# Attention pipeline reordering across engines, first-expert weight split moved from GpSimd to ScalarE/VectorE, and per-batch release of the down-projection accumulators

A Trainium2 kernel in raw Bass, reviewed for correctness before it was run.

## The reference

~~~python
import numpy as np
import jax
import jax.numpy as jnp
def _softmax(x, axis=-1):
    return jax.nn.softmax(x, axis=axis)
def _gelu(x):
    return jax.nn.gelu(x, approximate=True)
def _silu(x):
    return jax.nn.silu(x)
def _sigmoid(x):
    return jax.nn.sigmoid(x)
def _layernorm(x, axis=-1, eps=1e-05):
    m = jnp.mean(x, axis=axis, keepdims=True)
    v = jnp.var(x, axis=axis, keepdims=True)
    return (x - m) / jnp.sqrt(v + eps)
def _scatter_add(tgt, idx, src, axis=0):
    return tgt.at[idx].add(src)
def _segment_sum(src, seg, n):
    return jax.ops.segment_sum(src, seg, n)
kernel_name = 'mk_cond_resid_d2_seqx_r4_89a3e4'
def setup_inputs(seed: int=0):
    np.random.seed(seed)
    _w = jnp.asarray
    def _rec_inputs():
        import jax
        import jax.numpy as jnp
        _rk = jax.random.key(seed)
        x = 7.22e-05 + 1 * jax.random.normal(jax.random.fold_in(_rk, 1), (8, 256, 256), jnp.float32)
        _lenS = 256 - jax.random.randint(jax.random.fold_in(_rk, 7), (8,), 0, max(1, 256 // 4) + 1, jnp.int32)
        _lenS2 = 256 - jax.random.randint(jax.random.fold_in(_rk, 8), (8,), 0, max(1, 256 // 4) + 1, jnp.int32)
        fside_BxSxS_0 = 4.13588e-05 + 0.999923 * jax.random.normal(jax.random.fold_in(_rk, 11), (8, 256, 256), jnp.float32)
        itok_B_0_5 = jax.random.randint(jax.random.fold_in(_rk, 12), (8,), 0, 6, jnp.int32)
        fside_Bx8_0 = jax.random.uniform(jax.random.fold_in(_rk, 13), (8, 8), jnp.float32, 0.0, 0.556406)
        condB_sharedgateprob = jax.random.uniform(jax.random.fold_in(_rk, 14), (8,), jnp.float32, 0.0, 0.794948)
        return (x, fside_BxSxS_0, itok_B_0_5, fside_Bx8_0, condB_sharedgateprob)
    x, fside_BxSxS_0, itok_B_0_5, fside_Bx8_0, condB_sharedgateprob = _rec_inputs()
    def _L0_cond_setup():
        import jax, jax.numpy as jnp
        import numpy as np
        B, S, D = (8, 256, 256)
        NUM_STAGES = 6
        key = jax.random.key(seed)
        k1, k2, k3, k4, k5 = jax.random.split(key, 5)
        return {'query': jax.random.normal(k1, (B, S, D), dtype=jnp.float32), 'key': jax.random.normal(k2, (B, S, D), dtype=jnp.float32), 'value': jax.random.normal(k3, (B, S, D), dtype=jnp.float32), 'braak_embed': jax.random.normal(k4, (NUM_STAGES, D), dtype=jnp.float32), 'braak_stages': jax.random.randint(k5, (B,), 0, NUM_STAGES, dtype=jnp.int64)}
    _L0_cond_all = _L0_cond_setup()
    _L0_cond_in = {k: v for k, v in _L0_cond_all.items() if k in ('braak_embed',)}
    del _L0_cond_all
    def _L1_cond_setup():
        import jax, jax.numpy as jnp
        import numpy as np
        E, B, S, D, F = (8, 2, 256, 256, 1024)
        key = jax.random.key(seed)
        ks = jax.random.split(key, 9)
        sc_d = 1.0 / np.sqrt(D)
        sc_f = 1.0 / np.sqrt(F)
        hidden_states = jax.random.normal(ks[0], (B, S, D), dtype=jnp.float32)
        gating_probs = jax.nn.softmax(jax.random.normal(ks[1], (B, E), dtype=jnp.float32), axis=-1)
        shared_gate_prob = jax.nn.sigmoid(jax.random.normal(ks[2], (B, 1), dtype=jnp.float32))
        Wg = jax.random.normal(ks[3], (E, D, F), dtype=jnp.float32) * sc_d
        Wu = jax.random.normal(ks[4], (E, D, F), dtype=jnp.float32) * sc_d
        Wd = jax.random.normal(ks[5], (E, F, D), dtype=jnp.float32) * sc_f
        Sg = jax.random.normal(ks[6], (D, F), dtype=jnp.float32) * sc_d
        Su = jax.random.normal(ks[7], (D, F), dtype=jnp.float32) * sc_d
        Sd = jax.random.normal(ks[8], (F, D), dtype=jnp.float32) * sc_f
        return {'hidden_states': hidden_states, 'gating_probs': gating_probs, 'shared_gate_prob': shared_gate_prob, 'Wg': Wg, 'Wu': Wu, 'Wd': Wd, 'Sg': Sg, 'Su': Su, 'Sd': Sd}
    _L1_cond_all = _L1_cond_setup()
    _L1_cond_in = {k: v for k, v in _L1_cond_all.items() if k in ('Wg', 'Wu', 'Wd', 'Sg', 'Su', 'Sd')}
    del _L1_cond_all
    return {'x': x, 'fside_BxSxS_0': fside_BxSxS_0, 'itok_B_0_5': itok_B_0_5, 'fside_Bx8_0': fside_Bx8_0, 'condB_sharedgateprob': condB_sharedgateprob, 'L0_cond_braak_embed': _L0_cond_in['braak_embed'], 'L1_cond_Wg': _L1_cond_in['Wg'], 'L1_cond_Wu': _L1_cond_in['Wu'], 'L1_cond_Wd': _L1_cond_in['Wd'], 'L1_cond_Sg': _L1_cond_in['Sg'], 'L1_cond_Su': _L1_cond_in['Su'], 'L1_cond_Sd': _L1_cond_in['Sd']}
def reference(x, fside_BxSxS_0, itok_B_0_5, fside_Bx8_0, condB_sharedgateprob, L0_cond_braak_embed, L1_cond_Wg, L1_cond_Wu, L1_cond_Wd, L1_cond_Sg, L1_cond_Su, L1_cond_Sd):
    import jax
    import jax.numpy as jnp
    def _L0_cond_ref(query, key, value, braak_embed, braak_stages):
        import jax, jax.numpy as jnp
        import numpy as np
        B, S, D = (8, 256, 256)
        NUM_STAGES = 6
        bias = braak_embed[braak_stages][..., None]
        q = query + bias
        attn = jnp.einsum('bsd,btd->bst', q, key)
        attn = jax.nn.softmax(attn, axis=-1)
        return jnp.einsum('bst,btd->bsd', attn, value)
    def _L1_cond_ref(hidden_states, gating_probs, shared_gate_prob, Wg, Wu, Wd, Sg, Su, Sd):
        import jax, jax.numpy as jnp
        import numpy as np
        E, B, S, D, F = (8, 2, 256, 256, 1024)
        h = hidden_states
        g = jnp.einsum('bsd,edf->ebsf', h, Wg)
        u = jnp.einsum('bsd,edf->ebsf', h, Wu)
        expert_outs = jnp.einsum('ebsf,efd->ebsd', jax.nn.silu(g) * u, Wd)
        expert_output = jnp.einsum('be,ebsd->bsd', gating_probs, expert_outs)
        shared = jnp.einsum('bsf,fd->bsd', jax.nn.silu(h @ Sg) * (h @ Su), Sd)
        sg = shared_gate_prob[:, :, None]
        return (1.0 - sg) * expert_output + sg * shared
    x = x + _L0_cond_ref(x, fside_BxSxS_0, fside_BxSxS_0, L0_cond_braak_embed, itok_B_0_5)
    x = x + _L1_cond_ref(x, fside_Bx8_0, condB_sharedgateprob[:, None], L1_cond_Wg, L1_cond_Wu, L1_cond_Wd, L1_cond_Sg, L1_cond_Su, L1_cond_Sd)
    return x
_drawn_inputs = setup_inputs
def setup_inputs(seed=0):
    import zlib
    import numpy as np
    out = dict(_drawn_inputs(seed))
    spreads = {}
    factors = {}
    for name, (base, spread) in spreads.items():
        noise = np.random.default_rng([zlib.crc32(name.encode()), seed]).standard_normal(out[name].shape)
        drawn = base * np.exp(spread * noise) if base else spread * noise
        out[name] = jnp.asarray(drawn.astype(out[name].dtype))
    for name, factor in factors.items():
        out[name] = (out[name] * factor).astype(out[name].dtype)
    return out
~~~

## The kernel before

This version passed the check below.

~~~python
from contextlib import ExitStack
import concourse.bass as bass
from concourse import mybir
P = 128
F32 = mybir.dt.float32
F32R = mybir.dt.float32r
I32 = mybir.dt.int32
ALU = mybir.AluOpType
ACT = mybir.ActivationFunctionType
AX_X = mybir.AxisListType.X
def build(nc, x, key, stage, gating, shared_gate, embed, wg, wu, wd, sg, su, sd, out):
    B, S, D = x.shape
    E, _, F = wg.shape
    STAGES = embed.shape[0]
    DT = D // P
    ST = S // P
    FT = F // P
    BLK = 512
    BPB = BLK // S
    NB = B * S // BLK
    STEPS = NB * FT
    LAG = 2
    LAST = STEPS - FT
    assert D == 2 * P and S == 2 * P and NB == 4 and FT == 8 and B % 2 == 0
    with ExitStack() as ctx:
        def sb(name, shape, dt=F32):
            return ctx.enter_context(nc.sbuf_tensor(name, shape, dt))
        def sem(name):
            return ctx.enter_context(nc.semaphore(name))
        ident = sb("ident", [P, P])
        xn = [sb(f"xn{i}", [P, ST, D]) for i in range(2)]
        kn = [sb(f"kn{i}", [P, ST, D]) for i in range(2)]
        vn = [sb(f"vn{i}", [P, ST, D]) for i in range(2)]
        bias = sb("bias", [P, B, S])
        stage_sb = sb("stage_sb", [1, B], I32)
        qT = [sb(f"qT{i}", [P, DT, S]) for i in range(2)]
        kT = [sb(f"kT{i}", [P, DT, S]) for i in range(2)]
        probs = [sb(f"probs{i}", [P, ST, S]) for i in range(2)]
        probsT = sb("probsT", [P, ST, S])
        row_max = sb("row_max", [P, 2, ST])
        neg_max = sb("neg_max", [P, 2, ST])
        row_sum = sb("row_sum", [P, 2, ST])
        row_inv = sb("row_inv", [P, 2, ST])
        acc = sb("acc", [P, DT, B * S])
        x1hi = sb("x1hi", [P, DT, B * S], F32R)
        x1lo = sb("x1lo", [P, DT, B * S], F32R)
        gate_bc = sb("gate_bc", [P, B * E])
        shared_bc = sb("shared_bc", [P, B])
        unshared = sb("unshared", [P, B])
        coef = sb("coef", [P, (E + 1) * B])
        up_in = sb("up_in", [P, 2 * DT, F])
        down_in = sb("down_in", [P, FT, D])
        up_hi = sb("up_hi", [P, 2 * DT, F], F32R)
        up_lo = sb("up_lo", [P, 2 * DT, F], F32R)
        down_hi = sb("down_hi", [P, FT, D], F32R)
        down_lo = sb("down_lo", [P, FT, D], F32R)
        silu = [sb(f"silu{i}", [P, BLK]) for i in range(2)]
        h = [sb(f"h{i}", [P, BLK]) for i in range(2)]
        h_hi = [sb(f"h_hi{i}", [P, BLK], F32R) for i in range(2)]
        h_lo = [sb(f"h_lo{i}", [P, BLK], F32R) for i in range(2)]
        y = [sb(f"y{i}", [P, 2, D]) for i in range(2 * NB)]
        bank = [ctx.enter_context(nc.psum_tensor(f"bank{i}", [P, 512], F32)) for i in range(8)]
        xT_ps, g_ps = bank[0:2], bank[0:2]
        kT_ps, u_ps = bank[2:4], bank[2:4]
        s_ps, probsT_ps, attn_ps = bank[4:6], bank[6], bank[7]
        down_ps = [bank[4:6], bank[6:8]]
        ident_zeroed = sem("ident_zeroed")
        ident_ready = sem("ident_ready")
        stage_loaded = sem("stage_loaded")
        first_bias_loaded = [sem(f"first_bias_loaded{i}") for i in range(2)]
        bias_loaded = sem("bias_loaded")
        x_loaded = [sem(f"x_loaded{i}") for i in range(2)]
        k_loaded = [sem(f"k_loaded{i}") for i in range(2)]
        v_loaded = [sem(f"v_loaded{i}") for i in range(2)]
        gates_loaded = sem("gates_loaded")
        unshared_ready = sem("unshared_ready")
        coef_ready = sem("coef_ready")
        xT_done = sem("xT_done")
        kT_done = sem("kT_done")
        xT_copied = sem("xT_copied")
        kT_copied = sem("kT_copied")
        q_ready = sem("q_ready")
        scores_done = sem("scores_done")
        max_ready = sem("max_ready")
        neg_ready = sem("neg_ready")
        exp_done = sem("exp_done")
        inv_ready = sem("inv_ready")
        probs_ready = sem("probs_ready")
        probsT_done = sem("probsT_done")
        probsT_copied = sem("probsT_copied")
        attn_done = sem("attn_done")
        x1_ready = sem("x1_ready")
        x1hi_ready = sem("x1hi_ready")
        x1lo_ready = sem("x1lo_ready")
        w_loaded = sem("w_loaded")
        w_hi_ready = sem("w_hi_ready")
        w_ready = sem("w_ready")
        g_done = sem("g_done")
        u_done = sem("u_done")
        silu_done = sem("silu_done")
        h_done = sem("h_done")
        h_hi_ready = sem("h_hi_ready")
        h_ready = sem("h_ready")
        down_done = sem("down_done")
        down_free = sem("down_free")
        out_T_done = sem("out_T_done")
        y_ready = sem("y_ready")
        y_stored = sem("y_stored")
        UP_LOADS = 3 * 16
        def cols(b, n=1):
            return bass.ds(b * S, n * S)
        def w_tile(up, down, f):
            return up[:, :, f * P:(f + 1) * P], down[:, f, :]
        block = ctx.enter_context(nc.Block())
        @block.sync
        def _(sp):
            def load_rows(dst, src, b, loaded):
                sp.dma_start(dst, src[bass.ds(b, 1)].rearrange("o (t p) d -> p (o t) d", p=P)).then_inc(loaded, 16)
            sp.dma_start(stage_sb[:, :], stage.rearrange("(o b) -> o b", o=1)).then_inc(stage_loaded, 16)
            for b in range(2):
                load_rows(xn[b][:, :, :], x, b, x_loaded[b])
                load_rows(kn[b][:, :, :], key, b, k_loaded[b])
            sp.wait_ge(stage_loaded, 16)
            for b in range(B):
                row = sp.value_load(stage_sb[0:1, b:b + 1], min_val=0, max_val=STAGES - 1)
                sp.dma_start(bias[:, b, :], embed[bass.ds(row, 1), :].partition_broadcast(P)).then_inc(
                    first_bias_loaded[b] if b < 2 else bias_loaded, 16)
                if b < 2:
                    load_rows(vn[b][:, :, :], key, b, v_loaded[b])
            sp.dma_start(gate_bc[:, :], gating.rearrange("(o b) e -> o (b e)", o=1).partition_broadcast(P)).then_inc(gates_loaded, 16)
            sp.dma_start(shared_bc[:, :], shared_gate.rearrange("(o b) -> o b", o=1).partition_broadcast(P)).then_inc(gates_loaded, 16)
            def load_xk(b, slot):
                sp.wait_ge(xT_done, b - 1)
                load_rows(xn[slot][:, :, :], x, b, x_loaded[slot])
                sp.wait_ge(kT_done, b - 1)
                load_rows(kn[slot][:, :, :], key, b, k_loaded[slot])
            def load_v(b, slot):
                sp.wait_ge(attn_done, b - 1)
                load_rows(vn[slot][:, :, :], key, b, v_loaded[slot])
            load_xk(2, 0)
            with sp.Fori(2, B - 3, 2) as b:
                for i in range(2):
                    load_v(b + i, i)
                    load_xk(b + i + 1, (i + 1) % 2)
            load_v(B - 2, 0)
            load_xk(B - 1, 1)
            load_v(B - 1, 1)
            def load_expert(g_src, u_src, d_src, e):
                sp.wait_ge(w_ready, e * FT)
                sp.dma_start(up_in[:, 0:DT, :], g_src).then_inc(w_loaded, 16)
                sp.dma_start(up_in[:, DT:2 * DT, :], u_src).then_inc(w_loaded, 16)
                sp.dma_start(down_in[:, :, :], d_src).then_inc(w_loaded, 16)
            with sp.Fori(1, E) as e:
                load_expert(wg[bass.ds(e, 1)].rearrange("o (t p) f -> p (o t) f", p=P),
                            wu[bass.ds(e, 1)].rearrange("o (t p) f -> p (o t) f", p=P),
                            wd[bass.ds(e, 1)].rearrange("o (t p) d -> p (o t) d", p=P), e)
            load_expert(sg.rearrange("(t p) f -> p t f", p=P), su.rearrange("(t p) f -> p t f", p=P),
                        sd.rearrange("(t p) d -> p t d", p=P), E)
            rows = out.rearrange("b s d -> (b s) d").rearrange("(n t p) d -> n p t d", t=2, p=P)
            for n in range(2 * NB):
                sp.wait_ge(y_ready, n + 1)
                sp.dma_start(rows[n], y[n][:, :, :]).then_inc(y_stored, 16)
            sp.wait_ge(y_stored, 2 * NB * 16)
        @block.tensor
        def _(pe):
            def transpose_xk(b, slot):
                pe.wait_ge(x_loaded[slot], 16 * (b // 2) + 16)
                for d in range(DT):
                    for t in range(ST):
                        last = pe.transpose(xT_ps[slot][:, d * S + t * P:d * S + (t + 1) * P],
                                            xn[slot][:, t, d * P:(d + 1) * P], ident[:, :])
                last.then_inc(xT_done, 1)
                pe.wait_ge(k_loaded[slot], 16 * (b // 2) + 16)
                for d in range(DT):
                    for t in range(ST):
                        last = pe.transpose(kT_ps[slot][:, d * S + t * P:d * S + (t + 1) * P],
                                            kn[slot][:, t, d * P:(d + 1) * P], ident[:, :])
                last.then_inc(kT_done, 1)
            def scores(b, slot):
                pe.wait_ge(q_ready, b + 1)
                pe.wait_ge(kT_copied, b + 1)
                for t in range(ST):
                    for d in range(DT):
                        last = pe.matmul(s_ps[slot][:, t * S:(t + 1) * S], qT[slot][:, d, t * P:(t + 1) * P],
                                         kT[slot][:, d, :], start=(d == 0), stop=(d == DT - 1))
                last.then_inc(scores_done, 1)
            def transpose_probs(b, slot):
                pe.wait_ge(probs_ready, b + 1)
                for k in range(ST):
                    for t in range(ST):
                        last = pe.transpose(probsT_ps[:, k * S + t * P:k * S + (t + 1) * P],
                                            probs[slot][:, t, k * P:(k + 1) * P], ident[:, :])
                last.then_inc(probsT_done, 1)
            def attend(b, slot):
                pe.wait_ge(v_loaded[slot], 16 * (b // 2) + 16)
                pe.wait_ge(probsT_copied, b + 1)
                for d in range(DT):
                    for k in range(ST):
                        last = pe.matmul(attn_ps[:, d * S:(d + 1) * S], vn[slot][:, k, d * P:(d + 1) * P],
                                         probsT[:, k, :], start=(k == 0), stop=(k == ST - 1))
                last.then_inc(attn_done, 1)
            def up(j):
                n, f = j // FT % NB, j % FT
                for ps, at, done in ((g_ps, 0, g_done), (u_ps, DT, u_done)):
                    k = 0
                    for w, a in ((up_hi, x1lo), (up_hi, x1hi), (up_lo, x1hi)):
                        for d in range(DT):
                            last = pe.matmul(ps[j % 2][:, :], w[:, at + d, f * P:(f + 1) * P],
                                             a[:, d, n * BLK:(n + 1) * BLK], start=(k == 0), stop=(k == 3 * DT - 1))
                            k += 1
                    last.then_inc(done, 1)
            def down(j):
                n, f = j // FT % NB, j % FT
                for d in range(DT):
                    for k, (w, a) in enumerate(((down_hi, h_lo), (down_hi, h_hi), (down_lo, h_hi))):
                        last = pe.matmul(down_ps[n % 2][d][:, :], w[:, f, d * P:(d + 1) * P], a[j % 2][:, :],
                                         start=(f == 0 and k == 0), stop=(f == FT - 1 and k == 2))
                last.then_inc(down_done, 1)
            def expert_steps(e, last):
                for j in range(STEPS):
                    a = j + LAG
                    if a < STEPS or not last:
                        pe.wait_ge(h_done, e * STEPS + a - 1)
                        if a < FT:
                            pe.wait_ge(w_ready, e * FT + a + 1)
                        if a >= STEPS:
                            pe.wait_ge(w_ready, e * FT + FT + a - STEPS + 1)
                        if a % FT == 0:
                            pe.wait_ge(x1lo_ready, BPB * (a // FT % NB + 1))
                        up(a)
                    pe.wait_ge(h_ready, e * STEPS + j + 1)
                    if j % FT == 0:
                        pe.wait_ge(down_free, e * NB + j // FT + 1)
                        if last and j // FT >= 2:
                            pe.wait_ge(y_ready, 2 * (j // FT - 1))
                    down(j)
                    if last and j >= FT and j % FT == LAG:
                        transpose_out(j // FT - 1)
                if last:
                    transpose_out(NB - 1)
            def transpose_out(n):
                pe.wait_ge(down_free, E * NB + n + 3)
                for half in range(2):
                    for t in range(2):
                        for d in range(DT):
                            c = n * BLK + (2 * half + t) * P
                            last = pe.transpose(down_ps[n % 2][half][:, t * D + d * P:t * D + (d + 1) * P],
                                                acc[:, d, c:c + P], ident[:, :])
                    last.then_inc(out_T_done, 1)
            pe.wait_ge(ident_ready, 1)
            transpose_xk(0, 0)
            scores(0, 0)
            transpose_xk(1, 1)
            with pe.Fori(1, B - 2, 2) as b:
                for i in range(2):
                    slot = (1 + i) % 2
                    transpose_probs(b + (i - 1), 1 - slot)
                    scores(b + i, slot)
                    attend(b + (i - 1), 1 - slot)
                    transpose_xk(b + (i + 1), 1 - slot)
            transpose_probs(B - 2, 0)
            scores(B - 1, 1)
            attend(B - 2, 0)
            pe.wait_ge(w_ready, 1)
            pe.wait_ge(x1lo_ready, BPB)
            up(0)
            transpose_probs(B - 1, 1)
            pe.wait_ge(w_ready, 2)
            up(1)
            attend(B - 1, 1)
            with pe.Fori(0, E) as e:
                expert_steps(e, False)
            expert_steps(E, True)
        @block.scalar
        def _(act):
            act.dma_start(up_in[:, 0:DT, :], wg[0].rearrange("(t p) f -> p t f", p=P)).then_inc(w_loaded, 16)
            act.dma_start(up_in[:, DT:2 * DT, :], wu[0].rearrange("(t p) f -> p t f", p=P)).then_inc(w_loaded, 16)
            act.dma_start(down_in[:, :, :], wd[0].rearrange("(t p) d -> p t d", p=P)).then_inc(w_loaded, 16)
            def copy_xk(b, slot):
                act.wait_ge(xT_done, b + 1)
                act.copy(acc[:, :, cols(b)], xT_ps[slot][:, :].rearrange("p (d s) -> p d s", d=DT)).then_inc(xT_copied, 1)
                act.wait_ge(kT_done, b + 1)
                act.copy(kT[slot][:, :, :], kT_ps[slot][:, :].rearrange("p (d s) -> p d s", d=DT)).then_inc(kT_copied, 1)
            def exponentials(b, slot):
                act.wait_ge(neg_ready, b + 1)
                for t in range(ST):
                    last = act.activation(probs[slot][:, t, :], s_ps[slot][:, t * S:(t + 1) * S], ACT.Exp,
                                          bias=neg_max[:, slot, t:t + 1], accum_out=row_sum[:, slot, t:t + 1])
                last.then_inc(exp_done, 1)
            def copy_probsT(b):
                act.wait_ge(probsT_done, b + 1)
                act.copy(probsT[:, :, :], probsT_ps[:, :].rearrange("p (k s) -> p k s", k=ST)).then_inc(probsT_copied, 1)
            def x1_high(b):
                act.wait_ge(x1_ready, b + 1)
                act.copy(x1hi[:, :, cols(b)], acc[:, :, cols(b)]).then_inc(x1hi_ready, 1)
            def gate(t, j):
                act.wait_ge(g_done, t + 1)
                act.activation(silu[j % 2][:, :], g_ps[j % 2][:, :], ACT.Silu).then_inc(silu_done, 1)
            def weights_high(e, f):
                act.wait_ge(w_loaded, (e + 2) * UP_LOADS)
                act.wait_ge(down_done, e * STEPS + LAST + f + 1)
                (up_s, down_s), (up_d, down_d) = w_tile(up_in, down_in, f), w_tile(up_hi, down_hi, f)
                act.copy(up_d, up_s)
                act.copy(down_d, down_s).then_inc(w_hi_ready, 1)
            copy_xk(0, 0)
            exponentials(0, 0)
            copy_xk(1, 1)
            with act.Fori(1, B - 2, 2) as b:
                for i in range(2):
                    slot = (1 + i) % 2
                    copy_probsT(b + (i - 1))
                    exponentials(b + i, slot)
                    copy_xk(b + (i + 1), 1 - slot)
                    x1_high(b + (i - 1))
            copy_probsT(B - 2)
            exponentials(B - 1, 1)
            x1_high(B - 2)
            copy_probsT(B - 1)
            gate(0, 0)
            gate(1, 1)
            x1_high(B - 1)
            with act.Fori(0, E) as e:
                for j in range(STEPS):
                    gate(e * STEPS + j + LAG, j + LAG)
                    if j >= LAST:
                        weights_high(e, j - LAST)
            for j in range(STEPS):
                if j + LAG < STEPS:
                    gate(E * STEPS + j + LAG, j + LAG)
                if j > FT and j % FT == LAG:
                    n = j // FT - 1
                    for half in range(2):
                        act.wait_ge(out_T_done, 2 * n + half + 1)
                        act.copy(y[2 * n + half][:, :, :],
                                 down_ps[n % 2][half][:, :].rearrange("p (t d) -> p t d", t=2)).then_inc(y_ready, 1)
            for half in range(2):
                act.wait_ge(out_T_done, 2 * NB - 1 + half)
                act.copy(y[2 * NB - 2 + half][:, :, :],
                         down_ps[(NB - 1) % 2][half][:, :].rearrange("p (t d) -> p t d", t=2)).then_inc(y_ready, 1)
        @block.vector
        def _(dve):
            def queries(b, slot):
                dve.wait_ge(xT_copied, b + 1)
                if isinstance(b, int):
                    dve.wait_ge(first_bias_loaded[b], 16)
                else:
                    dve.wait_ge(bias_loaded, 16 * (B - 2))
                dve.tensor_tensor(qT[slot][:, :, :], acc[:, :, cols(b)],
                                  bias[:, bass.ds(b, 1), :].broadcast_to([P, DT, S]), ALU.add).then_inc(q_ready, 1)
            def maxima(b, slot):
                dve.wait_ge(scores_done, b + 1)
                dve.tensor_reduce(row_max[:, slot, :], s_ps[slot][:, :].rearrange("p (t s) -> p t s", t=ST),
                                  AX_X, ALU.max).then_inc(max_ready, 1)
                dve.wait_ge(max_ready, b + 1)
                dve.tensor_scalar(neg_max[:, slot, :], row_max[:, slot, :], -1.0, None, ALU.mult).then_inc(neg_ready, 1)
            def normalise(b, slot):
                dve.wait_ge(exp_done, b + 1)
                dve.reciprocal(row_inv[:, slot, :], row_sum[:, slot, :]).then_inc(inv_ready, 1)
                dve.wait_ge(inv_ready, b + 1)
                for t in range(ST):
                    last = dve.tensor_scalar(probs[slot][:, t, :], probs[slot][:, t, :],
                                             row_inv[:, slot, t:t + 1], None, ALU.mult)
                last.then_inc(probs_ready, 1)
            def residual(b):
                dve.wait_ge(attn_done, b + 1)
                return dve.tensor_tensor(acc[:, :, cols(b)], attn_ps[:, :].rearrange("p (d s) -> p d s", d=DT),
                                         acc[:, :, cols(b)], ALU.add).then_inc(x1_ready, 1)
            def hidden(t, j):
                dve.wait_ge(silu_done, t + 1)
                dve.wait_ge(u_done, t + 1)
                dve.tensor_tensor(h[j % 2][:, :], u_ps[j % 2][:, :], silu[j % 2][:, :], ALU.mult).then_inc(h_done, 1)
                dve.wait_ge(h_done, t + 1)
                if j >= LAG:
                    dve.wait_ge(down_done, t - 1)
                dve.tensor_copy(h_hi[j % 2][:, :], h[j % 2][:, :]).then_inc(h_hi_ready, 1)
                dve.wait_ge(h_hi_ready, t + 1)
                dve.tensor_tensor(h_lo[j % 2][:, :], h[j % 2][:, :], h_hi[j % 2][:, :].bitcast(F32),
                                  ALU.subtract).then_inc(h_ready, 1)
            def take_block(e, n):
                dve.wait_ge(down_done, e * STEPS + (n + 1) * FT)
                for i in range(BPB):
                    b = BPB * n + i
                    for d in range(DT):
                        last = dve.scalar_tensor_tensor(acc[:, d, b * S:(b + 1) * S], down_ps[n % 2][d][:, i * S:(i + 1) * S],
                                                        coef[:, bass.ds(e * B + b, 1)], acc[:, d, b * S:(b + 1) * S],
                                                        ALU.mult, ALU.add)
                last.then_inc(down_free, 1)
            def weights_low(e, f):
                dve.wait_ge(w_hi_ready, (e + 1) * FT + f + 1)
                up_s, down_s = w_tile(up_in, down_in, f)
                up_h, down_h = w_tile(up_hi, down_hi, f)
                up_l, down_l = w_tile(up_lo, down_lo, f)
                dve.tensor_tensor(up_l, up_s, up_h.bitcast(F32), ALU.subtract)
                dve.tensor_tensor(down_l, down_s, down_h.bitcast(F32), ALU.subtract).then_inc(w_ready, 1)
            queries(0, 0)
            maxima(0, 0)
            normalise(0, 0)
            queries(1, 1)
            with dve.Fori(1, B - 2, 2) as b:
                for i in range(2):
                    slot = (1 + i) % 2
                    maxima(b + i, slot)
                    normalise(b + i, slot)
                    residual(b + (i - 1))
                    queries(b + (i + 1), 1 - slot)
            maxima(B - 1, 1)
            normalise(B - 1, 1)
            residual(B - 2)
            hidden(0, 0)
            residual(B - 1)
            dve.wait_ge(x1_ready, B)
            dve.tensor_copy(row_max[:, 0, :], row_max[:, 1, :]).then_inc(down_free, 2)
            hidden(1, 1)
            dve.wait_ge(coef_ready, 2)
            with dve.Fori(0, E) as e:
                for j in range(STEPS):
                    hidden(e * STEPS + j + LAG, j + LAG)
                    if j >= LAST:
                        weights_low(e, j - LAST)
                    if j % FT == FT - 1:
                        take_block(e, j // FT)
            for j in range(STEPS):
                if j + LAG < STEPS:
                    hidden(E * STEPS + j + LAG, j + LAG)
                if j % FT == FT - 1:
                    take_block(E, j // FT)
        @block.gpsimd
        def _(pool):
            pool.memset(ident[:, :], 0.0).then_inc(ident_zeroed, 1)
            pool.wait_ge(ident_zeroed, 1)
            pool.affine_select(out=ident[:, :], in_=ident[:, :], compare_op=ALU.not_equal, fill=1.0, base=0,
                               pattern=[[-1, P]], channel_multiplier=1).then_inc(ident_ready, 1)
            pool.wait_ge(gates_loaded, 32)
            pool.tensor_scalar(unshared[:, :], shared_bc[:, :], -1.0, 1.0, ALU.mult, ALU.add).then_inc(unshared_ready, 1)
            pool.tensor_copy(coef[:, E * B:(E + 1) * B], shared_bc[:, :]).then_inc(coef_ready, 1)
            pool.wait_ge(unshared_ready, 1)
            pool.tensor_tensor(coef[:, 0:E * B].rearrange("p (e b) -> p e b", e=E),
                               gate_bc[:, :].rearrange("p (b e) -> p e b", b=B),
                               unshared[:, :].rearrange("p (o b) -> p o b", o=1).broadcast_to([P, E, B]),
                               ALU.mult).then_inc(coef_ready, 1)
            def x1_low(b):
                pool.wait_ge(x1hi_ready, b + 1)
                pool.tensor_tensor(x1lo[:, :, cols(b)], acc[:, :, cols(b)], x1hi[:, :, cols(b)].bitcast(F32),
                                   ALU.subtract).then_inc(x1lo_ready, 1)
            def split_first(f):
                up_s, down_s = w_tile(up_in, down_in, f)
                up_h, down_h = w_tile(up_hi, down_hi, f)
                up_l, down_l = w_tile(up_lo, down_lo, f)
                pool.tensor_copy(up_h, up_s)
                pool.tensor_copy(down_h, down_s).then_inc(w_hi_ready, 1)
                pool.wait_ge(w_hi_ready, f + 1)
                pool.tensor_tensor(up_l, up_s, up_h.bitcast(F32), ALU.subtract)
                pool.tensor_tensor(down_l, down_s, down_h.bitcast(F32), ALU.subtract).then_inc(w_ready, 1)
            pool.wait_ge(w_loaded, UP_LOADS)
            for f in range(FT):
                split_first(f)
                x1_low(f)
_INS = ["x", "fside_BxSxS_0", "itok_B_0_5", "fside_Bx8_0", "condB_sharedgateprob", "L0_cond_braak_embed",
        "L1_cond_Wg", "L1_cond_Wu", "L1_cond_Wd", "L1_cond_Sg", "L1_cond_Su", "L1_cond_Sd"]
def kernel(**inputs):
    import numpy as np
    import concourse.bacc as bacc
    from concourse.bass_utils import run_bass_kernel_spmd
    nc = bacc.Bacc("TRN2", target_bir_lowering=False, num_devices=1)
    arrays, args = {}, []
    for name in _INS:
        a = np.ascontiguousarray(inputs[name])
        arrays[f"in_{name}"] = a
        args.append(nc.dram_tensor(f"in_{name}", a.shape, mybir.dt.from_np(a.dtype), kind="ExternalInput").ap())
    out = nc.dram_tensor("out", inputs["x"].shape, F32, kind="ExternalOutput").ap()
    build(nc, *args, out)
    r = run_bass_kernel_spmd(nc, [arrays], core_ids=[0])
    return r.results[0]["out"]
~~~

## The change

The change shortens the attention phase and the handover to the experts. Each batch's x/key transposes, copies and query adds are issued earlier. The first expert's hi/lo weight split and the x1 low parts move off GpSimd, so ScalarE and VectorE do them inside the attention loop. `down_free` now counts batches rather than blocks, so that the final output transposes can begin on the first half of a block as soon as its batch has been accumulated. The initial stage load and the expert-0 weight loads are rearranged on the ScalarE queue to let the first x and key rows through first.

~~~diff
--- before.py
+++ after.py
@@ -109,18 +109,18 @@
         UP_LOADS = 3 * 16
         def cols(b, n=1):
             return bass.ds(b * S, n * S)
         def w_tile(up, down, f):
-            return up[:, :, f * P:(f + 1) * P], down[:, f, :]
+            return up[:, :, bass.ds(f * P, P)], down[:, bass.ds(f, 1), :]
         block = ctx.enter_context(nc.Block())
         @block.sync
         def _(sp):
             def load_rows(dst, src, b, loaded):
                 sp.dma_start(dst, src[bass.ds(b, 1)].rearrange("o (t p) d -> p (o t) d", p=P)).then_inc(loaded, 16)
-            sp.dma_start(stage_sb[:, :], stage.rearrange("(o b) -> o b", o=1)).then_inc(stage_loaded, 16)
-            for b in range(2):
-                load_rows(xn[b][:, :, :], x, b, x_loaded[b])
-                load_rows(kn[b][:, :, :], key, b, k_loaded[b])
+            load_rows(xn[0][:, :, :], x, 0, x_loaded[0])
+            load_rows(kn[0][:, :, :], key, 0, k_loaded[0])
+            load_rows(xn[1][:, :, :], x, 1, x_loaded[1])
+            load_rows(kn[1][:, :, :], key, 1, k_loaded[1])
             sp.wait_ge(stage_loaded, 16)
             for b in range(B):
                 row = sp.value_load(stage_sb[0:1, b:b + 1], min_val=0, max_val=STAGES - 1)
                 sp.dma_start(bias[:, b, :], embed[bass.ds(row, 1), :].partition_broadcast(P)).then_inc(
@@ -193,22 +193,23 @@
                 last.then_inc(probsT_done, 1)
             def attend(b, slot):
                 pe.wait_ge(v_loaded[slot], 16 * (b // 2) + 16)
                 pe.wait_ge(probsT_copied, b + 1)
+                if not (isinstance(b, int) and b == 0):
+                    pe.wait_ge(x1_ready, b)
                 for d in range(DT):
                     for k in range(ST):
                         last = pe.matmul(attn_ps[:, d * S:(d + 1) * S], vn[slot][:, k, d * P:(d + 1) * P],
                                          probsT[:, k, :], start=(k == 0), stop=(k == ST - 1))
                 last.then_inc(attn_done, 1)
             def up(j):
                 n, f = j // FT % NB, j % FT
                 for ps, at, done in ((g_ps, 0, g_done), (u_ps, DT, u_done)):
-                    k = 0
-                    for w, a in ((up_hi, x1lo), (up_hi, x1hi), (up_lo, x1hi)):
-                        for d in range(DT):
+                    for d in range(DT):
+                        for k, (w, a) in enumerate(((up_hi, x1lo), (up_hi, x1hi), (up_lo, x1hi))):
                             last = pe.matmul(ps[j % 2][:, :], w[:, at + d, f * P:(f + 1) * P],
-                                             a[:, d, n * BLK:(n + 1) * BLK], start=(k == 0), stop=(k == 3 * DT - 1))
-                            k += 1
+                                             a[:, d, n * BLK:(n + 1) * BLK],
+                                             start=(d == 0 and k == 0), stop=(d == DT - 1 and k == 2))
                     last.then_inc(done, 1)
             def down(j):
                 n, f = j // FT % NB, j % FT
                 for d in range(DT):
@@ -229,19 +230,19 @@
                             pe.wait_ge(x1lo_ready, BPB * (a // FT % NB + 1))
                         up(a)
                     pe.wait_ge(h_ready, e * STEPS + j + 1)
                     if j % FT == 0:
-                        pe.wait_ge(down_free, e * NB + j // FT + 1)
+                        pe.wait_ge(down_free, e * B + BPB * (j // FT + 1))
                         if last and j // FT >= 2:
                             pe.wait_ge(y_ready, 2 * (j // FT - 1))
                     down(j)
                     if last and j >= FT and j % FT == LAG:
                         transpose_out(j // FT - 1)
                 if last:
                     transpose_out(NB - 1)
             def transpose_out(n):
-                pe.wait_ge(down_free, E * NB + n + 3)
                 for half in range(2):
+                    pe.wait_ge(down_free, E * B + BPB * (n + 2) + half + 1)
                     for t in range(2):
                         for d in range(DT):
                             c = n * BLK + (2 * half + t) * P
                             last = pe.transpose(down_ps[n % 2][half][:, t * D + d * P:t * D + (d + 1) * P],
@@ -255,10 +256,10 @@
                 for i in range(2):
                     slot = (1 + i) % 2
                     transpose_probs(b + (i - 1), 1 - slot)
                     scores(b + i, slot)
+                    transpose_xk(b + (i + 1), 1 - slot)
                     attend(b + (i - 1), 1 - slot)
-                    transpose_xk(b + (i + 1), 1 - slot)
             transpose_probs(B - 2, 0)
             scores(B - 1, 1)
             attend(B - 2, 0)
             pe.wait_ge(w_ready, 1)
@@ -272,14 +273,17 @@
                 expert_steps(e, False)
             expert_steps(E, True)
         @block.scalar
         def _(act):
+            act.dma_start(stage_sb[:, :], stage.rearrange("(o b) -> o b", o=1)).then_inc(stage_loaded, 16)
+            act.wait_ge(k_loaded[0], 16)
             act.dma_start(up_in[:, 0:DT, :], wg[0].rearrange("(t p) f -> p t f", p=P)).then_inc(w_loaded, 16)
             act.dma_start(up_in[:, DT:2 * DT, :], wu[0].rearrange("(t p) f -> p t f", p=P)).then_inc(w_loaded, 16)
             act.dma_start(down_in[:, :, :], wd[0].rearrange("(t p) d -> p t d", p=P)).then_inc(w_loaded, 16)
-            def copy_xk(b, slot):
+            def copy_x(b, slot):
                 act.wait_ge(xT_done, b + 1)
                 act.copy(acc[:, :, cols(b)], xT_ps[slot][:, :].rearrange("p (d s) -> p d s", d=DT)).then_inc(xT_copied, 1)
+            def copy_k(b, slot):
                 act.wait_ge(kT_done, b + 1)
                 act.copy(kT[slot][:, :, :], kT_ps[slot][:, :].rearrange("p (d s) -> p d s", d=DT)).then_inc(kT_copied, 1)
             def exponentials(b, slot):
                 act.wait_ge(neg_ready, b + 1)
@@ -295,36 +299,44 @@
                 act.copy(x1hi[:, :, cols(b)], acc[:, :, cols(b)]).then_inc(x1hi_ready, 1)
             def gate(t, j):
                 act.wait_ge(g_done, t + 1)
                 act.activation(silu[j % 2][:, :], g_ps[j % 2][:, :], ACT.Silu).then_inc(silu_done, 1)
-            def weights_high(e, f):
-                act.wait_ge(w_loaded, (e + 2) * UP_LOADS)
-                act.wait_ge(down_done, e * STEPS + LAST + f + 1)
+            def weights_high(f):
                 (up_s, down_s), (up_d, down_d) = w_tile(up_in, down_in, f), w_tile(up_hi, down_hi, f)
                 act.copy(up_d, up_s)
                 act.copy(down_d, down_s).then_inc(w_hi_ready, 1)
-            copy_xk(0, 0)
+            copy_x(0, 0)
+            copy_k(0, 0)
+            copy_x(1, 1)
             exponentials(0, 0)
-            copy_xk(1, 1)
+            copy_k(1, 1)
+            act.wait_ge(w_loaded, UP_LOADS)
             with act.Fori(1, B - 2, 2) as b:
                 for i in range(2):
                     slot = (1 + i) % 2
                     copy_probsT(b + (i - 1))
+                    copy_x(b + (i + 1), 1 - slot)
                     exponentials(b + i, slot)
-                    copy_xk(b + (i + 1), 1 - slot)
+                    copy_k(b + (i + 1), 1 - slot)
+                    weights_high(b + (i - 1))
                     x1_high(b + (i - 1))
             copy_probsT(B - 2)
+            weights_high(FT - 2)
             exponentials(B - 1, 1)
             x1_high(B - 2)
             copy_probsT(B - 1)
             gate(0, 0)
+            weights_high(FT - 1)
             gate(1, 1)
             x1_high(B - 1)
             with act.Fori(0, E) as e:
                 for j in range(STEPS):
                     gate(e * STEPS + j + LAG, j + LAG)
+                    if j == LAST:
+                        act.wait_ge(w_loaded, (e + 2) * UP_LOADS)
                     if j >= LAST:
-                        weights_high(e, j - LAST)
+                        act.wait_ge(down_done, e * STEPS + j + 1)
+                        weights_high(j - LAST)
             for j in range(STEPS):
                 if j + LAG < STEPS:
                     gate(E * STEPS + j + LAG, j + LAG)
                 if j > FT and j % FT == LAG:
@@ -364,8 +376,12 @@
             def residual(b):
                 dve.wait_ge(attn_done, b + 1)
                 return dve.tensor_tensor(acc[:, :, cols(b)], attn_ps[:, :].rearrange("p (d s) -> p d s", d=DT),
                                          acc[:, :, cols(b)], ALU.add).then_inc(x1_ready, 1)
+            def x1_low(b):
+                dve.wait_ge(x1hi_ready, b + 1)
+                dve.tensor_tensor(x1lo[:, :, cols(b)], acc[:, :, cols(b)], x1hi[:, :, cols(b)].bitcast(F32),
+                                  ALU.subtract).then_inc(x1lo_ready, 1)
             def hidden(t, j):
                 dve.wait_ge(silu_done, t + 1)
                 dve.wait_ge(u_done, t + 1)
                 dve.tensor_tensor(h[j % 2][:, :], u_ps[j % 2][:, :], silu[j % 2][:, :], ALU.mult).then_inc(h_done, 1)
@@ -383,41 +399,47 @@
                     for d in range(DT):
                         last = dve.scalar_tensor_tensor(acc[:, d, b * S:(b + 1) * S], down_ps[n % 2][d][:, i * S:(i + 1) * S],
                                                         coef[:, bass.ds(e * B + b, 1)], acc[:, d, b * S:(b + 1) * S],
                                                         ALU.mult, ALU.add)
-                last.then_inc(down_free, 1)
+                    last.then_inc(down_free, 1)
             def weights_low(e, f):
-                dve.wait_ge(w_hi_ready, (e + 1) * FT + f + 1)
+                dve.wait_ge(w_hi_ready, e * FT + f + 1)
                 up_s, down_s = w_tile(up_in, down_in, f)
                 up_h, down_h = w_tile(up_hi, down_hi, f)
                 up_l, down_l = w_tile(up_lo, down_lo, f)
                 dve.tensor_tensor(up_l, up_s, up_h.bitcast(F32), ALU.subtract)
                 dve.tensor_tensor(down_l, down_s, down_h.bitcast(F32), ALU.subtract).then_inc(w_ready, 1)
             queries(0, 0)
             maxima(0, 0)
+            queries(1, 1)
             normalise(0, 0)
-            queries(1, 1)
             with dve.Fori(1, B - 2, 2) as b:
                 for i in range(2):
                     slot = (1 + i) % 2
                     maxima(b + i, slot)
+                    queries(b + (i + 1), 1 - slot)
                     normalise(b + i, slot)
                     residual(b + (i - 1))
-                    queries(b + (i + 1), 1 - slot)
+                    weights_low(0, b + (i - 1))
+                    x1_low(b + (i - 1))
             maxima(B - 1, 1)
+            weights_low(0, FT - 2)
             normalise(B - 1, 1)
             residual(B - 2)
+            x1_low(B - 2)
             hidden(0, 0)
             residual(B - 1)
             dve.wait_ge(x1_ready, B)
-            dve.tensor_copy(row_max[:, 0, :], row_max[:, 1, :]).then_inc(down_free, 2)
+            dve.tensor_copy(row_max[:, 0, :], row_max[:, 1, :]).then_inc(down_free, 2 * BPB)
+            weights_low(0, FT - 1)
+            x1_low(B - 1)
             hidden(1, 1)
             dve.wait_ge(coef_ready, 2)
             with dve.Fori(0, E) as e:
                 for j in range(STEPS):
                     hidden(e * STEPS + j + LAG, j + LAG)
                     if j >= LAST:
-                        weights_low(e, j - LAST)
+                        weights_low(e + 1, j - LAST)
                     if j % FT == FT - 1:
                         take_block(e, j // FT)
             for j in range(STEPS):
                 if j + LAG < STEPS:
@@ -437,25 +459,8 @@
             pool.tensor_tensor(coef[:, 0:E * B].rearrange("p (e b) -> p e b", e=E),
                                gate_bc[:, :].rearrange("p (b e) -> p e b", b=B),
                                unshared[:, :].rearrange("p (o b) -> p o b", o=1).broadcast_to([P, E, B]),
                                ALU.mult).then_inc(coef_ready, 1)
-            def x1_low(b):
-                pool.wait_ge(x1hi_ready, b + 1)
-                pool.tensor_tensor(x1lo[:, :, cols(b)], acc[:, :, cols(b)], x1hi[:, :, cols(b)].bitcast(F32),
-                                   ALU.subtract).then_inc(x1lo_ready, 1)
-            def split_first(f):
-                up_s, down_s = w_tile(up_in, down_in, f)
-                up_h, down_h = w_tile(up_hi, down_hi, f)
-                up_l, down_l = w_tile(up_lo, down_lo, f)
-                pool.tensor_copy(up_h, up_s)
-                pool.tensor_copy(down_h, down_s).then_inc(w_hi_ready, 1)
-                pool.wait_ge(w_hi_ready, f + 1)
-                pool.tensor_tensor(up_l, up_s, up_h.bitcast(F32), ALU.subtract)
-                pool.tensor_tensor(down_l, down_s, down_h.bitcast(F32), ALU.subtract).then_inc(w_ready, 1)
-            pool.wait_ge(w_loaded, UP_LOADS)
-            for f in range(FT):
-                split_first(f)
-                x1_low(f)
 _INS = ["x", "fside_BxSxS_0", "itok_B_0_5", "fside_Bx8_0", "condB_sharedgateprob", "L0_cond_braak_embed",
         "L1_cond_Wg", "L1_cond_Wu", "L1_cond_Wd", "L1_cond_Sg", "L1_cond_Su", "L1_cond_Sd"]
 def kernel(**inputs):
     import numpy as np
~~~

## The check

The check is the build for the chip, then a run in the instruction-level simulator with its race detector on. The run must end, and the outputs must be finite and agree with the reference within bounds. The ways it can end:

A. it passes
B. a data race: two accesses to the same memory (SBUF, PSUM or DRAM) that nothing orders, a PSUM bank conflict among them
C. a semaphore race: a wait that different increments can meet, or an increment or clear that is not ordered with a wait and can change what the wait sees
D. deadlock or hang: instructions wait on each other for ever, whether the build finds the cycle, the simulator stops, or the run times out
E. NaN or inf turns up in an output or on the way
F. wrong values: finite, but they differ from the reference by more than the check allows
G. a read of memory that was never written or still holds another tile's data, or an access out of bounds
H. the build refuses the kernel: no space, an operand or instruction that the hardware rules do not allow, or a check of the builder such as low-precision accumulation
I. the chip stops the program with an error

## The review, before the run

**Attention loop, with c = b+i running 1..6.** PE runs `transpose_probs(c-1)`, `scores(c)`, `transpose_xk(c+1)`, `attend(c-1)`.
- No deadlock over loads: `transpose_xk(c+1)` needs SP's `load_xk(c+1)`. That sits behind `load_v(c)`, which waits `attn_done >= c-1`, and those attends are in earlier PE trips.
- `xT_ps`/`kT_ps` reuse: `scores(c)` has waited `q_ready` and `kT_copied` at c+1, so both older copies have finished. Safe.
- `attn_ps`: queries now precede `residual`, so the old implicit order is gone. The new `pe.wait_ge(x1_ready, b)` replaces it. Value 0 on the first trip is trivially met. Safe.
- `s_ps`, `probs`, `neg_max`, `row_sum`: `scores(c)` follows `transpose_probs(c-1)`, hence `normalise(c-1)` and `exp_done`. Safe.
- `qT`/`kT`: `queries(c+1)` follows `maxima(c)` and `copy_k(c+1)` follows `exponentials(c)`. Both imply `scores(c)` is done. Safe.

**Weights.**
- `weights_high`/`weights_low` cover f = 0..5 in the loop, then 6 and 7, giving eight increments of `w_hi_ready` and `w_ready`.
- Later experts wait `(e+1)*FT+f+1`, which matches.
- SP refills `up_in` only after `w_ready >= 8`.
- `x1_low` on DVE reads `acc` after `x1hi_ready`, which transitively follows `residual`. Safe.

**Tail.** `up(0)` needs `w_ready >= 1` and `x1lo_ready >= 2`, both already produced. `attend(7)` needs `residual(6)`, which follows `attend(6)`. No cycle.

**`k_loaded[0]`** gains a ScalarE wait at 16. The second load into that slot starts only after `kT_done >= 1`, so the first 16 are always load 0. Safe.

**`up` accumulation order.** There is one start and one stop per bank, with the same six products. Numerics are unaffected up to rounding.

**`down_free` counts.** The seed is 4, and each `take_block` adds 2. `down` for block n waits `e*8 + 2(n+1)`, which is exactly the release of block n-2. Safe.

**`transpose_out`, least trusted.** It now waits inside the half loop: `pe.wait_ge(down_free, E * B + BPB * (n + 2) + half + 1)`. For half 0 this is met after batch i=0 of `take_block(E, n)`.

The `acc` operand is then ready, because half 0 reads only the columns of batch 2n. The destination is a different matter. `down_ps[n % 2][half]` is indexed by half here, but in `take_block` the same index is d, and each bank holds both batches: `down_ps[n % 2][d][:, i * S:(i + 1) * S]`.

So half 0 overwrites columns 0..511 of the d=0 bank. The DVE instruction for i=1, d=0 still has to read columns 256..511 of that bank.

For n = 0..2 another wait hides this. `transpose_out(n)` runs after `down(8n+10)`, whose `h_ready` wait covers a `hidden` that DVE issues after all of `take_block(E, n)`.

For n = 3, the call after the loop has no such cover:
- The last PE wait before it is `h_ready` for step 31. DVE finishes that step before `take_block(E, 3)`.
- Half 0 waits for 64+10+1 = 75. The count reaches 75 after i=0 and 76 after i=1.
- At 75, PE starts fp32 transposes into `bank[6]` while DVE goes straight on to i=1, d=0, reading `bank[6][:, 256:512]`.

Nothing orders these two. The t=1 transposes overwrite the very bytes being read. Even the t=0 writes share the bank and quadrants with the read, which the Trainium skill's PSUM page describes as a collision that raises an error and is not arbitrated. The old code waited for the whole block (`E * NB + n + 3`) and had no such window. Half 1 waits for 76 and is sound.

**Build risk.** Dynamic `bass.ds` slices with `bitcast` on DVE and extra registers are small doubts. The earlier code already used similar dynamic slices.

Chances: A 4%, B 88%, C 2%, D 1%, E 0.5%, F 2%, G 0.5%, H 1.5%, I 0.5%.

Forecast: B

## The result

The version failed with a data race.

~~~text
PsumBankConflict: PSUM bank conflict (core 0): PE WRITE(bank6) and the earlier DVE READ(bank6) both use PSUM bank 6, partitions 0-31, and nothing orders them: the earlier instruction is DVE instruction #1216 and engine PE is only synchronized with DVE instructions through #1215. Two engines may not access one 2048-byte PSUM bank within the same 32-partition quadrant at the same time, reads included and whether or not their bytes overlap (here partitions 0-127 on DVE and 0-127 on PE): the bank is one single-ported RAM per partition and the hardware does not arbitrate. On trn2 the NEFF runs to completion and NRT reports TRAINIUM_NC_ERROR_TYPE_PSUM_COLLISION (NRT_EXEC_COMPLETED_WITH_ERR, code 1004), a colliding read can return corrupted data and a colliding Activation or DVE write is mostly dropped; measured for every pairing of a PE write, an Activation read or write and a DVE read or write in one block, clean across quadrants and across banks. Order the two with a semaphore wait, or put them on different banks. (neuron-cc's scheduler fences such pairs, in a pass concourse does not run; Tile serializes the accesses to each PSUM bank.)
Prior Instruction I-3111 : DVE TensorScalarPtr out=[dt.float32@acc_set+1792:[[4096, 128], [1, 256]]] in=[dt.float32@bank6_set+256:[[512, 128], [1, 256]], dt.float32@coef_set+71:[[72, 128], [1, 1]], dt.float32@acc_set+1792:[[4096, 128], [1, 256]]] op0=AluOpType.mult reverse0=False op1=AluOpType.add reverse1=False apply_transpose=False is_tensor_scalar_addr=False is_scalar_tensor_tensor=True is_tensor_tensor_scan=False negate_second_output=False 
Current Instruction I-1848 :  PE Matmult wait:S[down_free]>=75 out=[dt.float32@bank6_set:[[512, 128], [1, 128]]] in=[dt.float32@ident_set:[[128, 128], [1, 128]], dt.float32@acc_set+1536:[[4096, 128], [1, 128]]] start_tensor_calc=True stop_tensor_calc=True is_transpose=True tile_size=(128, 128) tile_position=(0, 0) 
~~~

## The repair

A later version passed the same check. Against the failing version:

~~~diff
--- before.py
+++ after.py
@@ -64,6 +64,7 @@
         kT_ps, u_ps = bank[2:4], bank[2:4]
         s_ps, probsT_ps, attn_ps = bank[4:6], bank[6], bank[7]
         down_ps = [bank[4:6], bank[6:8]]
+        out_ps = [down_ps[n % 2] for n in range(NB - 1)] + [g_ps]
         ident_zeroed = sem("ident_zeroed")
         ident_ready = sem("ident_ready")
         stage_loaded = sem("stage_loaded")
@@ -138,12 +139,12 @@
                 sp.wait_ge(attn_done, b - 1)
                 load_rows(vn[slot][:, :, :], key, b, v_loaded[slot])
             load_xk(2, 0)
+            load_xk(3, 1)
             with sp.Fori(2, B - 3, 2) as b:
                 for i in range(2):
+                    load_xk(b + (i + 2), i)
                     load_v(b + i, i)
-                    load_xk(b + i + 1, (i + 1) % 2)
             load_v(B - 2, 0)
-            load_xk(B - 1, 1)
             load_v(B - 1, 1)
             def load_expert(g_src, u_src, d_src, e):
                 sp.wait_ge(w_ready, e * FT)
@@ -245,7 +246,7 @@
                     for t in range(2):
                         for d in range(DT):
                             c = n * BLK + (2 * half + t) * P
-                            last = pe.transpose(down_ps[n % 2][half][:, t * D + d * P:t * D + (d + 1) * P],
+                            last = pe.transpose(out_ps[n][half][:, t * D + d * P:t * D + (d + 1) * P],
                                                 acc[:, d, c:c + P], ident[:, :])
                     last.then_inc(out_T_done, 1)
             pe.wait_ge(ident_ready, 1)
@@ -344,11 +345,11 @@
                     for half in range(2):
                         act.wait_ge(out_T_done, 2 * n + half + 1)
                         act.copy(y[2 * n + half][:, :, :],
-                                 down_ps[n % 2][half][:, :].rearrange("p (t d) -> p t d", t=2)).then_inc(y_ready, 1)
+                                 out_ps[n][half][:, :].rearrange("p (t d) -> p t d", t=2)).then_inc(y_ready, 1)
             for half in range(2):
                 act.wait_ge(out_T_done, 2 * NB - 1 + half)
                 act.copy(y[2 * NB - 2 + half][:, :, :],
-                         down_ps[(NB - 1) % 2][half][:, :].rearrange("p (t d) -> p t d", t=2)).then_inc(y_ready, 1)
+                         out_ps[NB - 1][half][:, :].rearrange("p (t d) -> p t d", t=2)).then_inc(y_ready, 1)
         @block.vector
         def _(dve):
             def queries(b, slot):
~~~

## Which parts matter

Each of these was run through the same check:

- only the part of the repair at lines 67 to 67 (from `ident_zeroed = sem("ident_zeroed")`) of the failing version: failed with a data race, as before
- only the part of the repair at lines 141 to 146 (from `with sp.Fori(2, B - 3, 2) as b:`) of the failing version: failed with a data race, as before
- the repair without its part at lines 141 to 146 (from `with sp.Fori(2, B - 3, 2) as b:`) of the failing version: passed the check
- the repair without its part at lines 248 to 248 (from `last = pe.transpose(down_ps[n % 2][half][:, t * D + d * P:t * D + (d +`) of the failing version: failed with a data race, as before
- the repair without its part at lines 347 to 347 (from `down_ps[n % 2][half][:, :].rearrange("p (t d) -> p t d", t=2)).then_in`) of the failing version: passed the check
- the repair without its part at lines 351 to 351 (from `down_ps[(NB - 1) % 2][half][:, :].rearrange("p (t d) -> p t d", t=2)).`) of the failing version: failed with a data race ("PsumBankConflict: PSUM bank conflict (core 0): Activation READ(bank6) and the earlier DVE READ(bank6) both use PSUM bank 6, partitions 0-31, and nothing orders them: the earlier instruction is DVE instruction #1216 and engine Activation is only synchronized with DVE instructions through #1215. Two engines may not access one 2048-byte PSUM bank within the same 32-partition quadrant at the same time, reads included and whether or not their bytes overlap (here partitions 0-127 on DVE and 0-127 on Activation): the bank is one single-ported RAM per partition ")

## Why

**The fault.** The change splits the release of a down block by batch and splits the wait of the output transposes by half. It then treats the two splits as the same split of the PSUM banks, and they are not.

In `take_block`, the bank index is `d` and each bank holds both batches of the block: `down_ps[n % 2][d][:, i * S:(i + 1) * S]`. The increment `last.then_inc(down_free, 1)` now comes after each batch `i`.

In `transpose_out`, the bank index is `half`: `down_ps[n % 2][half][:, t * D + d * P:t * D + (d + 1) * P]`. Half 0 writes the whole 512 columns of the first bank. Its wait is `pe.wait_ge(down_free, E * B + BPB * (n + 2) + half + 1)`, which releases it after batch `i = 0`. DVE still has to read columns 256 to 511 of that bank for `i = 1, d = 0`.

**The tool's message.** With `E = B = 8`, `BPB = 2`, `n = 3` and `half = 0`, the threshold is 64 + 10 + 1 = 75, the printed `wait:S[down_free]>=75`. The PE source `acc_set+1536` is `n * BLK` for `n = 3`, so this is the first transpose of half 0 of the last block.

The DVE operands `acc_set+1792`, `bank6_set+256` and `coef_set+71` give batch 7 (7 × 256 = 1792), `i = 1`, `d = 0` and `e * B + b` = 71. The count 75 comes from the instruction just before it, `i = 0, d = 1`. That is why PE is synchronized through #1215 and not #1216.

**Why only the last block.** For `n` = 0 to 2, `transpose_out(n)` follows `down(8n + 10)`, which waits on `h_ready` for step 8n + 10. DVE issues that `hidden` at loop index 8n + 8, after `take_block(E, n)` at 8n + 7. For `n = 3` the last `h_ready` wait is for step 31, issued at index 29, while `take_block(E, 3)` runs at index 31.

**The repair.** Three lines act together:
- `out_ps = [down_ps[n % 2] for n in range(NB - 1)] + [g_ps]` sends the last block's transposes to banks 0 and 1.
- The PE transpose now writes `out_ps[n][half]`. Without this line the version failed as before.
- The final ScalarE copy now reads `out_ps[NB - 1][half]`. Without this line it failed with a ScalarE read of bank 6 against the same DVE read. By the code it would also copy a bank the transposes no longer wrote, though that run stopped at the conflict.

The definition alone changes nothing, since nothing uses it, and that run failed as before.

This cures the fault. DVE does not read banks 0 and 1, and by step 31 `hidden` has waited on `silu_done`, so ScalarE has finished its `gate` reads of `g_ps`. The `acc` columns of half 0 were already complete at count 75, so the early start is kept.

Two parts do not matter here. The `load_xk` reordering on SP is unrelated: leaving it out passed, and alone it still failed. The copy inside the ScalarE loop only meets `n` = 0 to 2, where `out_ps[n]` is `down_ps[n % 2]`, and leaving it out passed.

A smaller repair would make both halves of the last block wait for 76, giving up its early start (not run).

**Not settled.** No run shows output values, so the size of any numerical error is unknown.

## On a chip

It would most likely do harm. The Trainium skill's PSUM page says that a TensorE write and a VectorE read on one bank and quadrant at the same time are not arbitrated, raise a collision error (status 1004) and mostly give wrong read data. By the code, the `t = 1` transposes could also overwrite the partial sums of batch 7 before DVE reads them; whether the two instructions overlap in time on a chip is not shown.

## The review in hindsight

The forecast was right, and the tool confirmed the exact pair: PE waiting for 75 and the DVE instruction for `i = 1, d = 0` on bank 6.

The deciding step was to compare what the second index means on each side: `down_ps[n % 2][half]` "is indexed by half here, but in `take_block` the same index is d, and each bank holds both batches". Checking only the `acc` operand would have made the new wait look correct, because the columns read by half 0 are complete at that count.

The second useful step was asking which call sites had another wait covering them. That narrowed the fault to `n = 3`, the call after the loop, and the later runs agree: the repair moves only that block, and the version passes.

The review also noted that the `t = 0` writes, which touch different columns from the DVE read, already conflict because they share the bank. The reported PE instruction is one of those. No real flaw stands out in the steps that led to the forecast.

## What to carry to other kernels

When a release is made finer, check that the waiter's destination is covered as well as its source: list which banks the consumer overwrites and which the releasing engine still has to read. Two indices into the same buffer list, here `d` on one side and `half` on the other, can cut the storage in different directions. For PSUM, count by bank and quadrant, since disjoint columns still conflict. Check the call after the loop separately, because later steps may order every other trip by accident.
